# A change to a kernel

A Trainium2 kernel in raw Bass. Each change is traced through the code before it is run; then its result is given, and at the end why.

## The inputs

From the reference program:

~~~python
kernel_name = 'mk_conv_preact_d4_conv_nchw16_5314a9'
~~~

The reference program's inputs, by name, type and shape:

~~~text
x: float32 [512, 16, 64, 64]
L0_conv_digit_mean: float32 [28, 28]
L0_conv_where_w1: float32 [1369, 200]
L0_conv_where_b1: float32 [200]
L0_conv_where_w2: float32 [200, 200]
L0_conv_where_b2: float32 [200]
L0_conv_where_wloc: float32 [100, 2]
L0_conv_where_bloc: float32 [2]
L0_conv_what_w1: float32 [784, 400]
L0_conv_what_b1: float32 [400]
L0_conv_what_w2: float32 [400, 200]
L0_conv_what_b2: float32 [200]
L0_conv_what_wloc: float32 [200, 10]
L0_conv_what_bloc: float32 [10]
L0_conv_dec_w1: float32 [10, 200]
L0_conv_dec_b1: float32 [200]
L0_conv_dec_w2: float32 [200, 400]
L0_conv_dec_b2: float32 [400]
L0_conv_dec_w3: float32 [400, 784]
L0_conv_dec_b3: float32 [784]
L1_conv_w_real: float32 [16, 16, 3, 3]
L1_conv_w_imag: float32 [16, 16, 3, 3]
L1_conv_b_real: float32 [16]
L1_conv_b_imag: float32 [16]
L2_conv_K: float32 [3, 3, 16, 16]
~~~

## The kernel

This version passes the check below. Parts that the changes do not touch are left out, as marked.

~~~python
from contextlib import ExitStack
import numpy as np
import concourse.bass as bass
from concourse import mybir
F32 = mybir.dt.float32
ALU = mybir.AluOpType
ACT = mybir.ActivationFunctionType
AX = mybir.AxisListType.X
B, C, N = 512, 16, 64
S = 8
SH = S // 2
GROUPS = B // S
FR = S * C
D = 28
CO = N - D + 1
PH, XS = 3, 13
CM = PH * CO
TAPS = 15
HID = 100
# ... lines 20 to 22 left out
NA = N + 3
NH = 34
WB = 11
# ... lines 26 to 43 stand in the diff
}
# ... lines 45 to 52 left out
def constants():
# ... lines 54 to 72 left out
    ok = np.zeros((128, XS))
    for ph in range(PH):
        for x in range(XS):
            if PH * x + ph < CO:
                ok[ph * CO:(ph + 1) * CO, x] = 1
# ... lines 78 to 85 stand in the diff
            for par in range(2):
# ... lines 87 to 93 left out
    sb = np.ones((4, 2, C, 2, 2, C))
# ... lines 95 to 100 left out
def layouts(a):
# ... lines 102 to 104 left out
    for e in range(2 * TAPS):
        for ph in range(PH):
            if 0 <= e - ph < D:
# ... lines 108 to 123 stand in the diff
    t[:, 32 - D:] = a["L0_conv_what_w1"].reshape(D, D, 400)[::-1, ::-1].reshape(4, 7, D, 400).transpose(0, 2, 1, 3)
# ... lines 125 to 153 left out
    for ky in range(3):
        for kx in range(3):
            for w_ in range(6):
# ... lines 157 to 165 stand in the diff
        def sb(name, *shape):
            return ctx.enter_context(nc.sbuf_tensor(name, [128, *shape], F32))
        def view(t, off, *dims):
            row = t.shape[1]
            return bass.AP(tensor=t[:, :].tensor, offset=off, ap=[[row, 128]] + [list(d) for d in dims])
        def rows(t, p0, p1, off, *dims):
            row = t.shape[1]
            return bass.AP(tensor=t[:, :].tensor, offset=p0 * row + off, ap=[[row, p1 - p0]] + [list(d) for d in dims])
        tab = {}
# ... lines 175 to 179 left out
        raw = sb("raw", 4096)
        x1 = sb("x1", 4096)
        digit = sb("digit", S * 128)
# ... lines 183 to 189 stand in the diff
        bsmall = sb("bsmall", 320)
        PS = ctx.enter_context(nc.psum_tensor("PS", [128, 8 * 512], F32))
        def bank(b, p0, p1, off, *dims):
            return bass.AP(tensor=PS[:, :].tensor, offset=p0 * 4096 + b * 512 + off, ap=[[4096, p1 - p0]] + [list(d) for d in dims])
        WY, WX, O1, DG, NY = 0, 1792, 3840, 5632, 6528
        AA, RBX, RBY, SG = 0, 2048, 4096, 6144
# ... lines 196 to 202 stand in the diff
        YK = 0
        SQ = 0
        V2, Y2O, PRODS, OUT = 0, 2816, 2048, 3584
        BST, BMS, BRS, BNM, BTV, ES = 0, 64, 96, 128, 160, 192
# ... lines 207 to 215 left out
        def passed(eng):
            eng.sem_inc(waits_passed, 1)
        on = {n: ctx.enter_context(nc.semaphore(n)) for n in [*SIGNALS, *HALF_SIGNALS]}
        per = {**SIGNALS, **HALF_SIGNALS}
        waits_passed = ctx.enter_context(nc.semaphore("waits_passed"))
        loaded = ctx.enter_context(nc.semaphore("tables_loaded"))
# ... lines 222 to 228 stand in the diff
        @block.sync
        def _(sp):
            for n in PERSIST:
                a = src[n]
                sp.dma_start(tab[n][0:a.shape[0], :], a if len(a.shape) == 2 else a.rearrange("a b c -> a (b c)")).then_inc(loaded, 16)
# ... lines 234 to 239 stand in the diff
            for a, b in ((0, 1), (65, 68)):
# ... lines 241 to 253 stand in the diff
            def layer0_copies(a):
# ... lines 255 to 260 left out
            def layer0_profiles(a):
# ... lines 262 to 346 left out
            def half_out(t):
# ... lines 348 to 350 left out
                for s4 in range(SH):
                    dst = out[bass.ds(b0 + s4, 1)].rearrange("s (p h) (n e) m -> (s n) (p h) (e m)", h=2, e=2)
                    sp.dma_start(dst, rows(work, 32 * s4, 32 * s4 + 32, OUT, (128, 16), (1, 128))).then_inc(on["out_stored"], 16)
# ... lines 354 to 375 stand in the diff
            layer0_profiles(0)
# ... lines 377 to 395 left out
                nc.gpsimd.tensor_tensor(w, w, view(cut, RBX, (1, 2048)), ALU.mult).then_inc(on["wrx_normed"], 1)
        @block.scalar
        def _(act):
            def copy(o, i):
                return nc.scalar.activation(o, i, ACT.Copy)
# ... lines 401 to 407 left out
                nc.scalar.activation(v, v, ACT.Sqrt).then_inc(on["deviation"], 1)
# ... lines 409 to 420 stand in the diff
                nc.scalar.activation(view(small, ZT, (1, 2)), view(small, ZI, (1, 2)), ACT.Tanh).then_inc(on["where_tanh"], 1)
# ... lines 422 to 426 left out
            def layer0_profiles(a):
                act.wait_ge(on["profiles_turned"], a * per["profiles_turned"] + 1)
                copy(rows(big, 0, PROF, 0, (1, 2 * FR)), bank(2, 0, PROF, 0, (1, 2 * FR)))
                copy(rows(big, 0, 2 * D, 2 * FR, (1, FR)), bank(2, 0, 2 * D, 2 * FR, (1, FR))).then_inc(on["turned_profiles_copied"], 1)
            def layer0_cut(a):
                for k in range(8):
                    act.wait_ge(on["o1"], a * per["o1"] + k + 1)
# ... lines 434 to 444 stand in the diff
                    ins = nc.scalar.activation(rows(big, 0, HID, HW1 + FR * k, (1, FR)), bank(0, 0, HID, FR * k, (1, FR)), ACT.Relu,
# ... lines 446 to 452 left out
            def layer0_dec(a):
# ... lines 454 to 464 left out
                                               bias=rows(tab["dec_b2"], 0, HID, k, (1, 1)))
# ... lines 466 to 475 stand in the diff
                nc.scalar.activation(sq, half(i, 0, (512, 8), (1, 256)), ACT.Square).then_inc(on["b_squares"], 1)
                act.wait_ge(on["b_variance"], t * per["b_variance"] + k)
# ... lines 478 to 484 stand in the diff
                    act.wait_ge(on["dft"], t * per["dft"] + k + 1)
                    w = min(7, 32 - 7 * k) * NA
                    copy(view(work, ZZ + 7 * NA * k, (1, w)), bank(4 + k % 4, 0, 128, 0, (1, w))).then_inc(on["dft_copied"], 1)
            def half_mix(t):
                for k in range(5):
                    act.wait_ge(on["mixed"], t * per["mixed"] + k + 1)
                    m = min(7, NH - 7 * k)
                    copy(view(fcb, 7 * k, (NH, KB * SH), (1, m)), bank(4 + k % 4, 0, 128, 0, (1, KB * SH), (KB * SH, m))).then_inc(on["mixed_copied"], 1)
# ... lines 493 to 498 stand in the diff
                for k in range(6):
# ... lines 500 to 505 stand in the diff
                for k in range(4):
                    act.wait_ge(on["turned"], t * per["turned"] + k + 1)
                    copy(view(work, OUT + 512 * k, (128, 4), (64, 2), (1, 64)), bank(4 + k, 0, 128, 0, (64, 4), (256, 2), (1, 64))).then_inc(on["turned_copied"], 1)
# ... lines 509 to 549 stand in the diff
            turn(groups - 1, None)
        @block.vector
        def _(dve):
            dve.wait_ge(loaded, TABLES)
            setup = [0]
            def step(ins):
                setup[0] += 1
                ins.then_inc(mixing, 1)
                dve.wait_ge(mixing, setup[0])
# ... lines 559 to 564 left out
            step(nc.vector.tensor_tensor(tmp[2], P(1), P(5), ALU.subtract))
# ... lines 566 to 580 stand in the diff
                ins.then_inc(on["vector_link"], 1)
                dve.wait_ge(on["vector_link"], a * per["vector_link"] + links["a"])
            def blink(ins, t):
                links["b"] = links.get("b", 0) % B_LINKS + 1
                ins.then_inc(on["b_link"], 1)
                dve.wait_ge(on["b_link"], t * per["b_link"] + links["b"])
# ... lines 587 to 605 left out
            def layer0_max(a):
                dve.wait_ge(on["conv_copied"], a * per["conv_copied"] + per["conv_copied"])
# ... lines 608 to 613 stand in the diff
                dve.wait_ge(on["max_spread"], a * per["max_spread"] + 1)
# ... lines 615 to 622 stand in the diff
                                               tab["where_bloc"][:, :], ALU.mult, ALU.add).then_inc(on["where_zz"], 1)
                dve.wait_ge(on["where_tanh"], a * per["where_tanh"] + 1)
                nc.vector.tensor_scalar(view(small, TT, (1, 2)), view(small, ZT, (1, 2)), 1.0, (N - D) / 2, ALU.add, ALU.mult).then_inc(on["shift"], 1)
            def layer0_profiles(a):
# ... lines 627 to 641 left out
                    nc.vector.tensor_scalar(view(small, SS + D * ax, (1, D)), view(tab["place"], D * ax, (1, D)), t_, 0.5, ALU.subtract, ALU.subtract)
                    o = 2 * D + N * ax
                    ins = nc.vector.tensor_scalar(view(small, SS + o, (1, N)), view(tab["place"], o, (1, N)), t_, 0.5, ALU.subtract, ALU.subtract)
# ... lines 645 to 653 left out
# ... lines 654 to 667 stand in the diff
                nc.vector.tensor_tensor(dg, dg, view(small, NX, (0, 7), (1, FR)), ALU.mult).then_inc(on["digits_normed"], 1)
# ... lines 669 to 673 left out
            def layer0_dec(a):
                dve.wait_ge(on["dec_tanh"], a * per["dec_tanh"] + 1)
                sg = rows(cut, 0, S, SG, (1, D * D))
                nc.vector.tensor_scalar(sg, sg, 0.5, 0.5, ALU.mult, ALU.add).then_inc(on["dec_sig"], 1)
            def layer0_aa(a):
                dve.wait_ge(on["rec_norms_loaded"], a * per["rec_norms_loaded"] + per["rec_norms_loaded"])
                for k in range(4):
                    dve.wait_ge(on["aa"], a * per["aa"] + k + 1)
                    nc.vector.tensor_tensor(view(cut, AA + 512 * k, (1, 512)), bank(k, 0, 128, 0, (1, 512)), view(cut, RBY + 512 * k, (1, 512)), ALU.mult).then_inc(on["aa_copied"], 1)
            def normalise(t, i, k, row):
# ... lines 684 to 698 left out
                wide = lambda o: view(bsmall, o, (SH, 8), (1, SH), (0, 64))
# ... lines 700 to 717 stand in the diff
                    for j in range(2):
                        o = half(i, 512 * (2 * k + j), (1, 2), (64, SH), (2, 32))
                        ins = nc.vector.tensor_tensor(o, o, bank(4 + k, 0, 128, 256 * j, (128, 2), (32, SH), (1, 32)), ALU.add)
# ... lines 721 to 726 stand in the diff
                dve.wait_ge(on["y2_loaded"], t * per["y2_loaded"] + per["y2_loaded"])
                xh = half(i, 0, (512, 8), (1, 256))
# ... lines 729 to 732 left out
                blink(nc.vector.tensor_reduce(view(bsmall, BST, (1, 32)), view(work, 0, (64, 32), (1, 64)), AX, ALU.add), t)
# ... lines 734 to 766 stand in the diff
# ... lines 767 to 776 left out
# ... lines 777 to 786 stand in the diff
            def layer0_conv(a, j):
                pe.wait_ge(on["xd_loaded"], a * per["xd_loaded"] + per["xd_loaded"])
                for e in range(TAPS):
                    ins = mm(bank(j, 0, CM, 0, (XS, 32), (1, XS)), view(tab["toep"], CM * e, (1, CM)),
                             view(cut, 1 + 64 * 32 * j + 2 * e, (64, 32), (3, XS)), start=e == 0, stop=e == TAPS - 1)
                ins.then_inc(on["conv"], 1)
# ... lines 793 to 819 stand in the diff
                    nc.tensor.transpose(bank(2, 0, PROF, FR * j, (1, FR)), view(small, PR + PROF * j, (1, PROF)), tab["ident"][:, :])
                nc.tensor.transpose(bank(2, 0, 2 * D, 2 * FR, (1, FR)), view(small, RN, (1, 2 * D)), tab["ident"][:, :]).then_inc(on["profiles_turned"], 1)
            def layer0_cut(a):
# ... lines 823 to 825 left out
                for k in range(8):
# ... lines 827 to 830 left out
                    for j in range(16):
                        fu = 16 * t4 + j
                        q2, s_, r = fu // 32, fu // 4 % 8, fu % 4
# ... lines 834 to 836 left out
            def layer0_digits(a):
                pe.wait_ge(on["o1_copied"], a * per["o1_copied"] + per["o1_copied"])
                passed(pe)
# ... lines 840 to 849 stand in the diff
# ... lines 850 to 864 left out
            def layer0_dec(a):
# ... lines 866 to 885 left out
            def layer0_aa(a):
                pe.wait_ge(on["digit_loaded"], a * per["digit_loaded"] + per["digit_loaded"])
                pe.wait_ge(on["rec_loaded"], a * per["rec_loaded"] + per["rec_loaded"])
                for k in range(4):
                    for j in range(2):
# ... lines 891 to 920 stand in the diff
            def half_freq(t):
                pe.wait_ge(on["moments"], t * per["moments"] + 1)
# ... lines 923 to 927 left out
            def half_mix(t):
# ... lines 929 to 933 left out
                for k in range(5):
                    if k >= 4:
                        pe.wait_ge(on["mixed_copied"], t * per["mixed_copied"] + k - 3)
                    for j in range(min(7, NH - 7 * k)):
                        for par in range(2):
                            n1 = 2 * (7 * k + j) + par
# ... lines 940 to 946 left out
            def half_inverse(t):
# ... lines 948 to 953 left out
                for k in range(4):
                    for j in range(2):
# ... lines 956 to 962 stand in the diff
                tap = lambda ky: view(tab["l2_taps"], 96 * ky, (1, 96))
                for k in range(6):
# ... lines 965 to 968 left out
# ... lines 969 to 975 stand in the diff
                    if k % 2 == 0:
                        pe.wait_ge(on["gate_prod"], t * per["gate_prod"] + k // 2 + 1)
                    mm(bank(4 + k, 0, 128, 0, (1, 512)), tab["halves"][:, :], view(work, PRODS + 512 * k, (1, 512)), start=True, stop=True).then_inc(on["gate_sum"], 1)
# ... lines 979 to 983 left out
                            ins = nc.tensor.transpose(bank(4 + k, 0, 128, 256 * par + 128 * j, (1, 128)), half(i, 512 * (2 * k + j) + par, (2, 128)), tab["ident"][:, :])
                    ins.then_inc(on["turned"], 1)
# ... lines 986 to 1023 stand in the diff
            layer0_digits(0)
# ... lines 1025 to 1031 stand in the diff
            turn(groups - 1, None)
# ... lines 1033 to 1044 left out
~~~

## The check

Each version is built for the chip and then run in the instruction-level simulator with its race detector on. The run must end, and the outputs must be finite and agree with the reference within bounds. A version can fail by a data race, a semaphore race, a deadlock, NaN or inf, wrong values, a read of memory that it has not written, or a refusal by the build. The simulator fills memory that was never written with NaN and refuses most reads of bytes that still belong to an earlier tile.

## Change 1, to the kernel above

~~~diff
--- before.py
+++ after.py
@@ -26,18 +26,18 @@
 CNT = 2 * N * N
 THR = 1000.0 * float(np.finfo(np.float32).eps)
 EPS = 1e-5
-MIX_STEPS = 13
+SETUP = 26
 LINKS = 23
-B_LINKS = 22
+B_LINKS = 21
 SIGNALS = {
     "raw_loaded": 256, "squares": 1, "sums": 1, "variance": 1, "deviation": 1, "stats": 1, "xn_ready": 1,
     "vector_link": LINKS, "xd_loaded": 128, "conv": 4, "conv_copied": 4, "conv_max": 1, "max_turned": 1,
-    "max_diag": 1, "max_spread": 1, "conv_shifted": 1, "conv_exp": 1, "exp_sum": 1, "exp_sum_copied": 1,
+    "max_diag": 1, "max_spread": 1, "conv_shifted": 1, "conv_exp": 1,
     "where_h1": 1, "where_h1_copied": 1, "where_h2": 1, "where_h2_copied": 1, "where_z": 1, "where_zz": 1,
     "where_tanh": 1, "shift": 1, "profile_abs": 1, "norms": 1, "profiles_turned": 1,
     "turned_profiles_copied": 1, "rec_stored": 32, "cut_stored": 32, "cut_loaded": 64,
     "cut_norms_loaded": 128, "rec_loaded": 128, "rec_norms_loaded": 128, "wrx_normed": 1, "o1": 8,
-    "o1_copied": 8, "digits": 8, "digits_copied_a": 4, "digits_copied_v": 4, "digits_normed": 1, "what_h1": 1,
+    "o1_copied": 8, "digits": 8, "digits_copied": 8, "digits_normed": 1, "what_h1": 1,
     "what_h1_copied": 1, "what_h2": 1, "what_h2_copied": 1, "what_sum": 1, "what_z": 1, "what_z_copied": 1,
     "dec_h1": 1, "dec_h1_copied": 1, "dec_h2": 1, "dec_h2_copied": 1, "dec_out": 1, "dec_tanh": 1,
     "dec_sig": 1, "dec_stored": 16, "digit_loaded": 64, "aa": 4, "aa_copied": 4, "x1": 8, "x1_copied": 8,
@@ -78,8 +78,7 @@
     k["ok"] = ok
     k["low"] = (1 - ok[:, XS - 1:]) * -1e30
     th = 2 * np.pi * n / N
-    k["cos"] = np.broadcast_to(np.cos(th), (128, N))
-    k["sin"] = np.broadcast_to(np.sin(th), (128, N))
+    k["cos_sin"] = np.broadcast_to(np.concatenate([np.cos(th), np.sin(th)]), (128, 2 * N))
     sel = np.zeros((2, 8, 2, SH, 8, 2, SH, 32))
     for a in range(8):
         for t in range(SH):
@@ -108,16 +107,20 @@
                 for y in range(CO):
                     t[e // 2, e % 2, y:y + D, ph, y] = k[:, e - ph]
     w["toep"] = t.reshape(TAPS, 128, CM).transpose(1, 0, 2)
-    t = np.zeros((PH, CO, XS, 2 * HID), np.float32)
+    t = np.zeros((PH, CO, XS, 2 * HID + 1), np.float32)
     w1 = a["L0_conv_where_w1"].reshape(CO, CO, 2 * HID)
     for ph in range(PH):
         for x in range(XS):
             if PH * x + ph < CO:
-                t[ph, :, x] = w1[:, PH * x + ph]
-    w["where_w1"] = t.reshape(CM, XS, 2 * HID)
-    w["where_b1"] = a["L0_conv_where_b1"][None]
-    w["where_w2"] = a["L0_conv_where_w2"].reshape(2, HID, 2 * HID)[:, :, :HID].transpose(1, 0, 2)
-    w["where_b2"] = a["L0_conv_where_b2"][None, :HID]
+                t[ph, :, x, 0] = 1
+                t[ph, :, x, 1:] = w1[:, PH * x + ph]
+    w["where_w1"] = t.reshape(CM, XS, 2 * HID + 1)
+    w["where_b1"] = np.broadcast_to(a["L0_conv_where_b1"], (128, 2 * HID))
+    t = np.zeros((HID + 1, 2, HID), np.float32)
+    t[0, 0] = a["L0_conv_where_b2"][:HID]
+    t[1:, 0] = a["L0_conv_where_w2"][:HID, :HID]
+    t[:HID, 1] = a["L0_conv_where_w2"][HID:, :HID]
+    w["where_w2"] = t
     w["where_wloc"] = a["L0_conv_where_wloc"]
     w["where_bloc"] = np.broadcast_to(a["L0_conv_where_bloc"], (128, 2))
     t = np.zeros((4, 32, 7, 400), np.float32)
@@ -157,9 +160,9 @@
                 t[ky, w_ + kx, :, w_] = kw[:, ky, kx]
     w["l2_taps"] = t.reshape(3, 128, 96).transpose(1, 0, 2)
     return {n_: np.ascontiguousarray(v) for n_, v in w.items()}
-PERSIST = ["toep", "where_w1", "where_b1", "where_w2", "where_b2", "where_wloc", "where_bloc", "what_w1", "what_b1",
+PERSIST = ["toep", "where_w1", "where_w2", "where_wloc", "where_bloc", "what_w1", "what_b1",
            "what_w2", "what_b2", "what_wloc", "what_bloc", "dec_w1", "dec_b1", "dec_w2", "dec_b2", "dec_w3",
-           "l1_bias", "l2_taps", "ident", "ones", "halves", "dft", "idft", "iota", "place", "ok", "low", "cos", "sin", "sel"]
+           "l1_bias", "l2_taps", "ident", "ones", "halves", "dft", "idft", "iota", "place", "ok", "low", "cos_sin", "sel"]
 def program(nc, x, out, src, groups=GROUPS):
     ctx = ExitStack()
     with ctx:
@@ -183,7 +186,7 @@
         cut = sb("cut", 8200)
         frm = sb("frm", 4096)
         fcb = sb("fcb", KB * SH * NH)
-        small = sb("small", 1904)
+        small = sb("small", 1712)
         big = sb("big", 840)
         d2 = sb("d2", 32)
         work = sb("work", 5632)
@@ -196,7 +199,7 @@
         WRY, WRX = 0, 2048
         PR, NX, TOT, RN, SS, TMP = 0, 384, 512, 696, 880, 1064
         ST, MS, RS, NM, TV = 1248, 1312, 1344, 1376, 1408
-        PM, DGM, SR, MX, ZT, TT, ZI = 1440, 1568, 1696, 1824, 1826, 1828, 1832
+        PM, DGM, MX, ZT, TT, ZI = 1440, 1568, 1696, 1698, 1700, 1704
         HW1, HW2, HS, ZW, D1 = 0, 512, 768, 784, 792
         H1, H2 = 0, 256
         XNB, ZZ, VV = 0, 2304, 0
@@ -222,7 +225,7 @@
         zeroed = ctx.enter_context(nc.semaphore("scratch_zeroed"))
         cleared = ctx.enter_context(nc.semaphore("buffers_cleared"))
         mixing = ctx.enter_context(nc.semaphore("mix_tables_ready"))
-        TABLES = 16 * (len(PERSIST) + 3)
+        TABLES = 16 * (len(PERSIST) + 4)
         half = lambda i, off, *d: view(x1, 256 * i + off, *d)
         flat = lambda t, off, *d: bass.AP(tensor=t.tensor, offset=off, ap=[list(e) for e in d])
         block = ctx.enter_context(nc.Block())
@@ -234,6 +237,7 @@
             sp.dma_start(view(cut, 0, (1, 384)), src["taps"].rearrange("a b c -> a (b c)")).then_inc(loaded, 16)
             sp.dma_start(view(cut, 384, (1, 64)), src["sign_a"]).then_inc(loaded, 16)
             sp.dma_start(view(cut, 448, (1, 64)), src["sign_b"]).then_inc(loaded, 16)
+            sp.dma_start(view(cut, 704, (1, 2 * HID)), src["where_b1"]).then_inc(loaded, 16)
             z = src["zero"]
             for a, b in ((0, 1), (34, 38), (69, 72)):
                 sp.dma_start(zs[a:b].rearrange("a b c -> a (b c)"), z[0:b - a, :]).then_inc(zeroed, 16)
@@ -241,13 +245,13 @@
                 sp.dma_start(xs[a:b].rearrange("a b c -> a (b c)"), z[0:b - a, 0:C * SH * N]).then_inc(zeroed, 16)
             sp.dma_start(y2s[63:64].rearrange("a b c -> a (b c)"), z[0:1, 0:C * SH * N]).then_inc(zeroed, 16)
             sp.wait_ge(zeroed, 16 * 6)
-            sp.wait_ge(mixing, MIX_STEPS)
+            sp.wait_ge(mixing, SETUP)
             def layer0_load(a, first):
                 b0 = a * S if first else sp.snap(a * S)
-                if not first:
-                    sp.wait_ge(on["x1"], a * per["x1"])
-                    passed(sp)
                 for s in range(S):
+                    if not first and s % 4 == 0:
+                        sp.wait_ge(on["x1"], a * per["x1"] - 4 + s)
+                        passed(sp)
                     for u in range(2):
                         d = x[bass.ds(b0 + s, 1), 8 * u:8 * u + 8].rearrange("s c n m -> n (s c) m")
                         sp.dma_start(rows(raw, 64 * u, 64 * u + 64, 512 * s, (64, 8), (1, 64)), d).then_inc(on["raw_loaded"], 16)
@@ -354,22 +358,23 @@
             def turn(g, a):
                 for i in range(2):
                     t = g * 2 + i if isinstance(g, int) else sp.snap(g * 2 + i)
-                    if a is not None and i == 0:
+                    first, second = a is not None and i == 0, a is not None and i == 1
+                    if first:
                         layer0_load(a, False)
                     half_windows(t)
-                    if a is not None and i == 0:
+                    if second:
+                        layer0_profiles(a)
+                    half_mixed(t)
+                    if first:
                         layer0_copies(a)
-                    if a is not None and i == 1:
+                    if second:
                         layer0_rec(a)
-                    half_mixed(t)
-                    if a is not None and i == 1:
+                    half_columns(t)
+                    if second:
                         layer0_rec_norms(a)
-                    half_columns(t)
-                    if a is not None and i == 1:
+                    half_back(t)
+                    if second:
                         layer0_digit(a)
-                    half_back(t)
-                    if a is not None and i == 0:
-                        layer0_profiles(a)
                     half_out(t)
             layer0_load(0, True)
             layer0_copies(0)
@@ -409,12 +414,14 @@
             def layer0_conv(a, j):
                 act.wait_ge(on["conv"], a * per["conv"] + j + 1)
                 copy(rows(fcb, 0, CM, 32 * j, (1, 32), (FR, XS)), bank(j, 0, CM, 0, (XS, 32), (1, XS))).then_inc(on["conv_copied"], 1)
-            def layer0_where(a):
+            def layer0_exp(a):
                 act.wait_ge(on["conv_shifted"], a * per["conv_shifted"] + 1)
                 fc = rows(fcb, 0, CM, 0, (1, XS * FR))
                 nc.scalar.activation(fc, fc, ACT.Exp).then_inc(on["conv_exp"], 1)
+            def layer0_hidden(a):
                 act.wait_ge(on["where_h1"], a * per["where_h1"] + 1)
-                nc.scalar.activation(rows(big, 0, HID, H1, (1, 256)), bank(2, 0, HID, 0, (1, 256)), ACT.Relu).then_inc(on["where_h1_copied"], 1)
+                nc.scalar.activation(rows(big, 0, HID + 1, H1, (1, FR)), bank(2, 0, HID + 1, 0, (1, FR)), ACT.Relu)
+                nc.scalar.activation(rows(big, 0, HID, H1 + FR, (1, FR)), bank(2, 0, HID, FR, (1, FR)), ACT.Relu).then_inc(on["where_h1_copied"], 1)
                 act.wait_ge(on["where_h2"], a * per["where_h2"] + 1)
                 nc.scalar.activation(rows(big, 0, HID, H2, (1, FR)), bank(0, 0, HID, 0, (1, FR)), ACT.Relu).then_inc(on["where_h2_copied"], 1)
                 act.wait_ge(on["where_zz"], a * per["where_zz"] + 1)
@@ -434,11 +441,11 @@
                     u = k // 4
                     copy(rows(cut, 64 * u, 64 * u + 64, O1 + 448 * (k % 4), (1, 448)), bank(k % 4, 64 * u, 64 * u + 64, 0, (1, 448))).then_inc(on["o1_copied"], 1)
             def layer0_digits(a):
-                for k in range(0, 8, 2):
+                for k in range(8):
                     act.wait_ge(on["digits"], a * per["digits"] + k + 1)
                     for q in range(4):
-                        ins = copy(rows(cut, 32 * q, 32 * q + 32, DG + 16 * (k // 2), (1, 16), (FR, 7)), bank(k % 4, 0, 32, 7 * q, (28, 16), (1, 7)))
-                    ins.then_inc(on["digits_copied_a"], 1)
+                        ins = copy(rows(cut, 32 * q, 32 * q + 32, DG + 64 * (k % 2) + 16 * (k // 2), (1, 16), (FR, 7)), bank(k % 4, 0, 32, 7 * q, (28, 16), (1, 7)))
+                    ins.then_inc(on["digits_copied"], 1)
             def layer0_what(a):
                 act.wait_ge(on["what_h1"], a * per["what_h1"] + 1)
                 for k in range(4):
@@ -466,10 +473,9 @@
                 ins.then_inc(on["dec_h2_copied"], 1)
                 act.wait_ge(on["dec_out"], a * per["dec_out"] + 1)
                 nc.scalar.activation(rows(cut, 0, S, SG, (392, 2), (1, 392)), bank(1, 0, S, 0, (512, 2), (1, 392)), ACT.Tanh, scale=0.5).then_inc(on["dec_tanh"], 1)
-            def layer0_x1(a):
-                for k in range(8):
-                    act.wait_ge(on["x1"], a * per["x1"] + k + 1)
-                    q, hs = k % 4, k // 4
+            def layer0_x1(a, hs):
+                for q in range(4):
+                    act.wait_ge(on["x1"], a * per["x1"] + 4 * hs + q + 1)
                     copy(view(x1, 1024 * q + 256 * hs, (512, 2), (1, 256)), bank(q, 0, 128, 0, (256, 2), (1, 256))).then_inc(on["x1_copied"], 1)
             def half_squares(t, i, k):
                 sq = view(work, SQ, (256, 8), (1, 256))
@@ -478,7 +484,7 @@
                 v = view(bsmall, BRS, (1, 32))
                 nc.scalar.activation(v, v, ACT.Sqrt).then_inc(on["b_deviation"], 1)
             def half_norm1(g, t, i):
-                act.wait_ge(on["x1_copied"], g * per["x1_copied"] + per["x1_copied"])
+                act.wait_ge(on["x1_copied"], g * per["x1_copied"] + 4 * i + 4)
                 half_squares(t, i, 1)
             def half_freq(t):
                 for k in range(5):
@@ -493,6 +499,7 @@
             def half_inverse(t, i):
                 act.wait_ge(on["corr"], t * per["corr"] + 1)
                 copy(view(bsmall, ES, (1, 128)), bank(4, 0, 128, 0, (1, 128))).then_inc(on["corr_copied"], 1)
+            def half_norm2(t, i):
                 act.wait_ge(on["x2_ready"], t * per["x2_ready"] + per["x2_ready"])
                 half_squares(t, i, 2)
             def half_conv2(t, i):
@@ -500,6 +507,7 @@
                     act.wait_ge(on["conv2"], t * per["conv2"] + k + 1)
                     m = SH * min(2, WB - 2 * k)
                     copy(rows(work, 0, 96, Y2O + 512 * k, (N, m), (1, N - 1)), bank(4 + k % 4, 0, 96, 0, (N, m), (1, N - 1))).then_inc(on["conv2_copied"], 1)
+            def half_norm3(t, i):
                 act.wait_ge(on["x3_ready"], t * per["x3_ready"] + 1)
                 half_squares(t, i, 3)
             def half_out(t):
@@ -509,41 +517,52 @@
             def turn(g, a):
                 for i in range(2):
                     t = g * 2 + i if isinstance(g, int) else act.snap(g * 2 + i)
+                    first, second = a is not None and i == 0, a is not None and i == 1
                     half_norm1(g, t, i)
+                    if i == 0:
+                        layer0_x1(g, 1)
+                    if second:
+                        layer0_exp(a)
+                        layer0_hidden(a)
                     half_freq(t)
-                    if a is not None and i == 0:
+                    if first:
                         layer0_squares(a)
-                    if a is not None and i == 1:
+                    if second:
+                        layer0_profiles(a)
+                    half_mix(t)
+                    if second:
                         layer0_cut(a)
-                    half_mix(t)
-                    if a is not None and i == 0:
+                    half_inverse(t, i)
+                    half_norm2(t, i)
+                    if first:
                         act.wait_ge(on["y_stored"], t * per["y_stored"] + per["y_stored"])
-                        for j in range(4):
-                            layer0_conv(a, j)
-                    if a is not None and i == 1:
+                        layer0_conv(a, 0)
+                        layer0_conv(a, 1)
+                    if second:
                         layer0_digits(a)
                         layer0_what(a)
-                    half_inverse(t, i)
-                    if a is not None and i == 0:
-                        layer0_where(a)
-                    if a is not None and i == 1:
+                    half_conv2(t, i)
+                    if second:
                         layer0_dec(a)
-                    half_conv2(t, i)
-                    if a is not None and i == 0:
-                        layer0_profiles(a)
+                    if first:
+                        layer0_conv(a, 2)
+                    half_norm3(t, i)
+                    if first:
+                        layer0_conv(a, 3)
+                    if second:
+                        layer0_x1(a, 0)
                     half_out(t)
-                if a is not None:
-                    layer0_x1(a)
             layer0_squares(0)
             for j in range(4):
                 layer0_conv(0, j)
-            layer0_where(0)
+            layer0_exp(0)
+            layer0_hidden(0)
             layer0_profiles(0)
             layer0_cut(0)
             layer0_digits(0)
             layer0_what(0)
             layer0_dec(0)
-            layer0_x1(0)
+            layer0_x1(0, 0)
             if groups > 1:
                 with act.Fori(0, groups - 1) as g:
                     turn(g, act.snap(g + 1))
@@ -566,15 +585,18 @@
             step(nc.vector.tensor_tensor(tmp[2], tmp[2], sb_, ALU.mult))
             mw = view(mix_w, 0, (64, N), (1, 64))
             t1 = view(frm, 0, (64, N), (1, 64))
-            ang = lambda n: view(tab[n], 0, (1, N), (0, 64))
+            ang = lambda j: view(tab["cos_sin"], N * j, (1, N), (0, 64))
             over = lambda j: view(cut, 512 + 64 * j, (0, N), (1, 64))
-            step(nc.vector.tensor_tensor(mw, ang("cos"), over(1), ALU.mult))
+            step(nc.vector.tensor_tensor(mw, ang(0), over(1), ALU.mult))
             step(nc.vector.tensor_tensor(mw, mw, over(0), ALU.add))
-            step(nc.vector.tensor_tensor(t1, ang("sin"), over(2), ALU.mult))
+            step(nc.vector.tensor_tensor(t1, ang(1), over(2), ALU.mult))
             step(nc.vector.tensor_tensor(mw, mw, t1, ALU.add))
             for j, (p, s_, c_) in enumerate(((0, sa, -1), (1, sb_, -1), (4, sa, -1), (5, sb_, 1))):
                 step(nc.vector.scalar_tensor_tensor(view(mix_e, 64 * j, (1, 64)), P(p), c_ / N, s_, ALU.mult, ALU.mult))
-            assert setup[0] == MIX_STEPS
+            for X in range(XS):
+                w = rows(tab["where_w1"], 0, CM, (2 * HID + 1) * X + 1, (1, 2 * HID))
+                step(nc.vector.scalar_tensor_tensor(w, rows(cut, 0, CM, 704, (1, 2 * HID)), rows(tab["ok"], 0, CM, X, (1, 1)), w, ALU.mult, ALU.add))
+            assert setup[0] == SETUP
             links = {}
             def link(ins, a):
                 links["a"] = links.get("a", 0) % LINKS + 1
@@ -608,6 +630,7 @@
                 last = rows(fcb, 0, CM, FR * (XS - 1), (1, FR))
                 link(nc.vector.tensor_scalar(last, last, rows(tab["ok"], 0, CM, XS - 1, (1, 1)), rows(tab["low"], 0, CM, 0, (1, 1)), ALU.mult, ALU.add), a)
                 nc.vector.tensor_reduce(rows(small, 0, CM, PM, (1, FR)), rows(fcb, 0, CM, 0, (1, FR), (FR, XS)), AX, ALU.max).then_inc(on["conv_max"], 1)
+            def layer0_shift(a):
                 dve.wait_ge(on["max_turned"], a * per["max_turned"] + 1)
                 link(nc.vector.tensor_reduce(view(small, MX, (1, 1)), bank(0, 0, 128, 0, (1, CM)), AX, ALU.max), a)
                 nc.vector.tensor_scalar(view(small, DGM, (1, 128)), tab["ident"][:, :], view(small, MX, (1, 1)), None, ALU.mult).then_inc(on["max_diag"], 1)
@@ -615,8 +638,6 @@
                 fc = rows(fcb, 0, CM, 0, (FR, XS), (1, FR))
                 nc.vector.tensor_tensor(fc, fc, bank(1, 0, CM, 0, (0, XS), (1, FR)), ALU.subtract).then_inc(on["conv_shifted"], 1)
             def layer0_where(a):
-                dve.wait_ge(on["exp_sum"], a * per["exp_sum"] + 1)
-                nc.vector.tensor_copy(rows(small, 0, 1, SR, (1, FR)), bank(0, 0, 1, 0, (1, FR))).then_inc(on["exp_sum_copied"], 1)
                 dve.wait_ge(on["where_z"], a * per["where_z"] + 1)
                 link(nc.vector.reciprocal(view(small, MX, (1, 1)), bank(1, 0, 128, 2, (1, 1))), a)
                 nc.vector.scalar_tensor_tensor(view(small, ZI, (1, 2)), bank(1, 0, 128, 0, (1, 2)), view(small, MX, (1, 1)),
@@ -654,14 +675,7 @@
                 link(nc.vector.reciprocal(v(TOT), v(TOT)), a)
                 nc.vector.tensor_tensor(v(RN), v(TOT), v(TMP), ALU.mult).then_inc(on["norms"], 1)
             def layer0_digits(a):
-                for k in range(1, 8, 2):
-                    dve.wait_ge(on["digits"], a * per["digits"] + k + 1)
-                    for q in range(4):
-                        ins = nc.vector.tensor_copy(rows(cut, 32 * q, 32 * q + 32, DG + 64 + 16 * (k // 2), (1, 16), (FR, 7)),
-                                                    bank(k % 4, 0, 32, 7 * q, (28, 16), (1, 7)))
-                    ins.then_inc(on["digits_copied_v"], 1)
-                dve.wait_ge(on["digits_copied_v"], a * per["digits_copied_v"] + per["digits_copied_v"])
-                dve.wait_ge(on["digits_copied_a"], a * per["digits_copied_a"] + per["digits_copied_a"])
+                dve.wait_ge(on["digits_copied"], a * per["digits_copied"] + per["digits_copied"])
                 dve.wait_ge(on["cut_norms_loaded"], a * per["cut_norms_loaded"] + per["cut_norms_loaded"])
                 dg = view(cut, DG, (FR, 7), (1, FR))
                 link(nc.vector.tensor_tensor(dg, dg, view(cut, NY, (FR, 7), (1, FR)), ALU.mult), a)
@@ -700,18 +714,19 @@
                 blink(nc.vector.tensor_tensor(dst, source, wide(BRS), ALU.mult), t)
                 nc.vector.tensor_tensor(dst, dst, wide(BNM), ALU.add).then_inc(on["b_xn_ready"], 1)
             def half_norm1(g, t, i):
-                dve.wait_ge(on["x1_copied"], g * per["x1_copied"] + per["x1_copied"])
+                dve.wait_ge(on["x1_copied"], g * per["x1_copied"] + 4 * i + 4)
                 normalise(t, i, 1, NA)
                 dve.wait_ge(on["b_xn_ready"], t * per["b_xn_ready"] + 1)
-                xn = view(work, XNB, (NA, 32), (1, 64))
+                xn = lambda n1: view(work, XNB + n1, (NA, 32), (1, 32))
+                v = lambda o: view(bsmall, o, (1, 32))
+                nc.vector.tensor_tensor(v(BTV), v(BST), v(BRS), ALU.mult)
                 dve.wait_ge(on["out_stored"], t * per["out_stored"] + 16)
-                for j, n in enumerate(("cos", "sin")):
-                    p = view(work, ZZ, (64, 32), (1, 64))
-                    blink(nc.vector.tensor_tensor(p, xn, view(tab[n], 0, (0, 32), (1, 64)), ALU.mult), t)
-                    ins = nc.vector.tensor_reduce(view(work, XNB + N + 1 + j, (NA, 32)), p, AX, ALU.add)
-                    if j == 0:
-                        blink(ins, t)
-                nc.vector.tensor_reduce(view(work, XNB + N, (NA, 32)), xn, AX, ALU.add).then_inc(on["moments"], 1)
+                fold = view(work, ZZ, (32, 32), (1, 32))
+                blink(nc.vector.tensor_tensor(fold, xn(0), xn(32), ALU.subtract), t)
+                prods = view(work, ZZ + 1024, (1024, 2), (32, 32), (1, 32))
+                blink(nc.vector.tensor_tensor(prods, view(work, ZZ, (0, 2), (32, 32), (1, 32)), view(tab["cos_sin"], 0, (N, 2), (0, 32), (1, 32)), ALU.mult), t)
+                nc.vector.tensor_reduce(view(work, XNB + N + 1, (1, 2), (NA, 32)), prods, AX, ALU.add)
+                nc.vector.scalar_tensor_tensor(view(work, XNB + N, (NA, 32)), v(BNM), float(N), v(BTV), ALU.mult, ALU.add).then_inc(on["moments"], 1)
             def half_inverse(t, i):
                 for k in range(4):
                     dve.wait_ge(on["idft"], t * per["idft"] + k + 1)
@@ -721,6 +736,7 @@
                     ins.then_inc(on["x2_ready"], 1)
                 dve.wait_ge(on["x2_ready"], t * per["x2_ready"] + per["x2_ready"])
                 normalise(t, i, 2, N)
+            def half_edge(t):
                 dve.wait_ge(on["v2_loaded"], t * per["v2_loaded"] + per["v2_loaded"])
                 nc.vector.memset(rows(work, 0, 96, Y2O + N - 1, (N, WB * SH)), 0.0).then_inc(on["edge_cleared"], 1)
             def half_layer3(t, i):
@@ -734,33 +750,42 @@
                 for j in range(2):
                     nc.vector.tensor_tensor(view(work, PRODS + 1024 * j, (64, 16), (1, 64)), view(work, 1024 * j, (64, 16), (1, 64)),
                                             view(bsmall, BST + 16 * (1 - j), (1, 16), (0, 64)), ALU.mult).then_inc(on["gate_prod"], 1)
+            def half_gate(t, i):
                 for k in range(4):
                     dve.wait_ge(on["gate_sum"], t * per["gate_sum"] + k + 1)
                     o = view(work, 512 * k, (1, 512))
                     nc.vector.scalar_tensor_tensor(o, bank(4 + k, 0, 128, 0, (1, 512)), 0.0, o, ALU.is_gt, ALU.mult).then_inc(on["gated"], 1)
                 dve.wait_ge(on["gated"], t * per["gated"] + per["gated"])
+                xh = half(i, 0, (512, 8), (1, 256))
                 nc.vector.tensor_tensor(xh, xh, view(work, 0, (256, 8), (1, 256)), ALU.add).then_inc(on["added"], 1)
             def turn(g, a):
                 for i in range(2):
                     t = g * 2 + i if isinstance(g, int) else dve.snap(g * 2 + i)
+                    first, second = a is not None and i == 0, a is not None and i == 1
                     half_norm1(g, t, i)
-                    if a is not None and i == 0:
+                    if first:
                         layer0_norm(a)
-                    if a is not None and i == 1:
+                    if second:
+                        layer0_where(a)
+                        layer0_profiles(a)
+                    half_inverse(t, i)
+                    if second:
                         layer0_digits(a)
                         layer0_what(a)
-                    half_inverse(t, i)
-                    if a is not None and i == 0:
-                        layer0_max(a)
-                        layer0_where(a)
-                        layer0_profiles(a)
-                    if a is not None and i == 1:
+                    half_edge(t)
+                    if second:
                         layer0_dec(a)
                     half_layer3(t, i)
-                    if a is not None and i == 1:
+                    if first:
+                        layer0_max(a)
+                    if second:
                         layer0_aa(a)
+                    half_gate(t, i)
+                    if first:
+                        layer0_shift(a)
             layer0_norm(0)
             layer0_max(0)
+            layer0_shift(0)
             layer0_where(0)
             layer0_profiles(0)
             layer0_digits(0)
@@ -777,10 +802,9 @@
         def _(pe):
             mm = nc.tensor.matmul
             pe.wait_ge(loaded, TABLES)
-            pe.wait_ge(mixing, MIX_STEPS)
+            pe.wait_ge(mixing, SETUP)
             pe.wait_ge(cleared, 4)
             fc = lambda X: rows(fcb, 0, CM, FR * X, (1, FR))
-            sr = rows(small, 0, 1, SR, (1, FR))
             def layer0_stats(a):
                 pe.wait_ge(on["sums"], a * per["sums"] + 1)
                 mm(bank(3, 0, 128, 0, (1, 64)), tab["halves"][:, :], view(small, ST, (1, 64)), start=True, stop=True).then_inc(on["stats"], 1)
@@ -793,27 +817,22 @@
             def layer0_max(a):
                 pe.wait_ge(on["conv_max"], a * per["conv_max"] + 1)
                 nc.tensor.transpose(bank(0, 0, 128, 0, (1, CM)), rows(small, 0, CM, PM, (1, FR)), rows(tab["ident"], 0, CM, 0, (1, CM))).then_inc(on["max_turned"], 1)
+            def layer0_spread(a):
                 pe.wait_ge(on["max_diag"], a * per["max_diag"] + 1)
                 mm(bank(1, 0, CM, 0, (1, FR)), view(tab["ones"], 0, (1, CM)), view(small, DGM, (1, FR)), start=True, stop=True).then_inc(on["max_spread"], 1)
             def layer0_where(a):
                 pe.wait_ge(on["conv_exp"], a * per["conv_exp"] + 1)
-                for X in range(XS):
-                    ins = mm(bank(0, 0, 1, 0, (1, FR)), rows(tab["ok"], 0, CM, X, (1, 1)), fc(X), start=X == 0, stop=X == XS - 1)
-                ins.then_inc(on["exp_sum"], 1)
-                for h in range(2):
+                for m, at in ((HID + 1, 0), (HID, HID + 1)):
                     for X in range(XS):
-                        mm(bank(2, 0, HID, FR * h, (1, FR)), rows(tab["where_w1"], 0, CM, 2 * HID * X + HID * h, (1, HID)), fc(X), start=X == 0, stop=False)
-                    if h == 0:
-                        pe.wait_ge(on["exp_sum_copied"], a * per["exp_sum_copied"] + 1)
-                    ins = mm(bank(2, 0, HID, FR * h, (1, FR)), rows(tab["where_b1"], 0, 1, HID * h, (1, HID)), sr, start=False, stop=True)
+                        ins = mm(bank(2, 0, m, FR if at else 0, (1, FR)), rows(tab["where_w1"], 0, CM, (2 * HID + 1) * X + at, (1, m)), fc(X), start=X == 0, stop=X == XS - 1)
                 ins.then_inc(on["where_h1"], 1)
                 pe.wait_ge(on["where_h1_copied"], a * per["where_h1_copied"] + 1)
-                for h in range(2):
-                    mm(bank(0, 0, HID, 0, (1, FR)), rows(tab["where_w2"], 0, HID, HID * h, (1, HID)), rows(big, 0, HID, H1 + FR * h, (1, FR)), start=h == 0, stop=False)
-                mm(bank(0, 0, HID, 0, (1, FR)), tab["where_b2"][0:1, :], sr, start=False, stop=True).then_inc(on["where_h2"], 1)
+                for h, m in ((0, HID + 1), (1, HID)):
+                    ins = mm(bank(0, 0, HID, 0, (1, FR)), rows(tab["where_w2"], 0, m, HID * h, (1, HID)), rows(big, 0, m, H1 + FR * h, (1, FR)), start=h == 0, stop=h == 1)
+                ins.then_inc(on["where_h2"], 1)
                 pe.wait_ge(on["where_h2_copied"], a * per["where_h2_copied"] + 1)
                 mm(bank(1, 0, 128, 0, (1, 2)), rows(big, 0, HID, H2, (1, FR)), tab["where_wloc"][0:HID, :], start=True, stop=True)
-                mm(bank(1, 0, 128, 2, (1, 1)), sr, rows(tab["ones"], 0, 1, 0, (1, 1)), start=True, stop=True).then_inc(on["where_z"], 1)
+                mm(bank(1, 0, 128, 2, (1, 1)), rows(big, 0, 1, H1, (1, FR)), rows(tab["ones"], 0, 1, 0, (1, 1)), start=True, stop=True).then_inc(on["where_z"], 1)
             def layer0_profiles(a):
                 pe.wait_ge(on["norms"], a * per["norms"] + 1)
                 for j in range(2):
@@ -840,10 +859,7 @@
                 for k in range(8):
                     u, t4 = k % 2, k // 2
                     if k >= 4:
-                        if u == 0:
-                            pe.wait_ge(on["digits_copied_a"], a * per["digits_copied_a"] + k // 2 - 1)
-                        else:
-                            pe.wait_ge(on["digits_copied_v"], a * per["digits_copied_v"] + k // 2 - 1)
+                        pe.wait_ge(on["digits_copied"], a * per["digits_copied"] + k - 3)
                         passed(pe)
                     for j in range(16):
                         fu = 16 * t4 + j
@@ -891,30 +907,33 @@
                         s_ = 2 * k + j
                         ins = mm(bank(k, 0, 128, 256 * j, (1, 256)), view(digit, 128 * s_, (1, 128)), view(frm, WRY + 256 * s_, (1, 256)), start=j == 0, stop=True, skip_group_check=True)
                     ins.then_inc(on["aa"], 1)
-            def layer0_x1(a):
-                pe.wait_ge(on["aa_copied"], a * per["aa_copied"] + per["aa_copied"])
-                pe.wait_ge(on["wrx_normed"], a * per["wrx_normed"] + 1)
-                for hs in range(2):
-                    for q in range(4):
-                        u = q // 2
-                        if hs:
-                            pe.wait_ge(on["x1_copied"], a * per["x1_copied"] + q + 1)
-                        for j in range(2):
-                            for s4 in range(4):
-                                s_ = 4 * hs + s4
-                                mm(bank(q, 0, 128, 256 * j + 64 * s4, (1, 64)),
-                                   rows(raw, 64 * u, 64 * u + 64, 512 * s_ + 256 * (q % 2) + 128 * j, (1, 128)),
-                                   rows(tab["ident"], 64 * u, 64 * u + 64, 64 * u, (1, 64)), start=j == 0 and s4 == 0, stop=False, skip_group_check=True)
-                    for s4 in range(4):
-                        for r in range(4):
-                            for q in range(4):
-                                s_ = 4 * hs + s4
-                                j, h = r // 2, r % 2
-                                ins = mm(bank(q, 64 * h, 64 * h + 64, 256 * j + 64 * s4, (1, 64)),
-                                         rows(frm, 32 * q, 32 * q + 32, WRX + 64 * (4 * s_ + r), (1, 64)),
-                                         rows(cut, 32 * q, 32 * q + 32, AA + 64 * (4 * s_ + r), (1, 64)), start=False, stop=True, skip_group_check=True)
-                                if s4 == 3 and r == 3:
-                                    ins.then_inc(on["x1"], 1)
+            def layer0_x_turned(a, hs):
+                for q in range(4):
+                    u = q // 2
+                    if hs:
+                        pe.wait_ge(on["x1_copied"], a * per["x1_copied"] + q + 1)
+                    for j in range(2):
+                        for s4 in range(4):
+                            s_ = 4 * hs + s4
+                            mm(bank(q, 0, 128, 256 * j + 64 * s4, (1, 64)),
+                               rows(raw, 64 * u, 64 * u + 64, 512 * s_ + 256 * (q % 2) + 128 * j, (1, 128)),
+                               rows(tab["ident"], 64 * u, 64 * u + 64, 64 * u, (1, 64)), start=j == 0 and s4 == 0, stop=False, is_transpose=True, skip_group_check=True)
+            def layer0_x1(a, hs):
+                if hs == 0:
+                    pe.wait_ge(on["aa_copied"], a * per["aa_copied"] + per["aa_copied"])
+                    passed(pe)
+                    pe.wait_ge(on["wrx_normed"], a * per["wrx_normed"] + 1)
+                    passed(pe)
+                for s4 in range(4):
+                    for r in range(4):
+                        for q in range(4):
+                            s_ = 4 * hs + s4
+                            j, h = r // 2, r % 2
+                            ins = mm(bank(q, 64 * h, 64 * h + 64, 256 * j + 64 * s4, (1, 64)),
+                                     rows(frm, 32 * q, 32 * q + 32, WRX + 64 * (4 * s_ + r), (1, 64)),
+                                     rows(cut, 32 * q, 32 * q + 32, AA + 64 * (4 * s_ + r), (1, 64)), start=False, stop=True, skip_group_check=True)
+                            if s4 == 3 and r == 3:
+                                ins.then_inc(on["x1"], 1)
             def half_stats(t, k):
                 pe.wait_ge(on["b_sums"], t * per["b_sums"] + k)
                 mm(bank(7, 0, 128, 0, (1, 64)), tab["ones"][:, :], view(bsmall, BST, (1, 64)), start=True, stop=True).then_inc(on["b_stats"], 1)
@@ -956,7 +975,6 @@
                         mm(bank(4 + k, 0, 128, 256 * j, (1, 256)), tab["idft"][:, :], view(work, YK + 2 * SH * NH * (2 * k + j), (NH, 2 * SH), (1, 32)),
                            start=j == 0, stop=False, skip_group_check=True)
                     mm(bank(4 + k, 0, 128, 0, (1, 512)), view(bsmall, ES, (1, 128)), view(tab["sel"], 512 * k, (1, 512)), start=False, stop=True, skip_group_check=True).then_inc(on["idft"], 1)
-                half_stats(t, 2)
             def half_conv2(t):
                 pe.wait_ge(on["v2_loaded"], t * per["v2_loaded"] + per["v2_loaded"])
                 pe.wait_ge(on["b_xn_ready"], t * per["b_xn_ready"] + 2)
@@ -969,7 +987,6 @@
                     mm(bank(b, 0, 96, 0, (1, N * m)), tap(1), view(work, v, (1, N * m)), start=True, stop=False, skip_group_check=True)
                     mm(bank(b, 0, 96, 1, (N, m), (1, N - 1)), tap(0), view(work, v, (N, m), (1, N - 1)), start=False, stop=False, skip_group_check=True)
                     mm(bank(b, 0, 96, 0, (N, m), (1, N - 1)), tap(2), view(work, v + 1, (N, m), (1, N - 1)), start=False, stop=True, skip_group_check=True).then_inc(on["conv2"], 1)
-                half_stats(t, 3)
             def half_gate(t, i):
                 pe.wait_ge(on["b_xn_ready"], t * per["b_xn_ready"] + 3)
                 for k in range(4):
@@ -986,38 +1003,54 @@
             def turn(g, a):
                 for i in range(2):
                     t = g * 2 + i if isinstance(g, int) else pe.snap(g * 2 + i)
+                    first, second = a is not None and i == 0, a is not None and i == 1
+                    if i == 0:
+                        layer0_x_turned(g, 1)
                     half_stats(t, 1)
+                    if i == 0:
+                        layer0_x1(g, 1)
+                    if second:
+                        layer0_where(a)
                     half_freq(t)
-                    if a is not None and i == 0:
+                    if first:
                         layer0_stats(a)
-                    if a is not None and i == 1:
+                    if second:
+                        layer0_profiles(a)
+                    half_mix(t)
+                    if second:
                         layer0_cut(a)
-                    half_mix(t)
-                    if a is not None and i == 0:
-                        for j in range(4):
-                            layer0_conv(a, j)
-                    if a is not None and i == 1:
+                    half_inverse(t)
+                    half_stats(t, 2)
+                    if first:
+                        layer0_conv(a, 0)
+                        layer0_conv(a, 1)
+                    if second:
                         layer0_digits(a)
                         layer0_what(a)
-                    half_inverse(t)
-                    if a is not None and i == 0:
+                    half_conv2(t)
+                    if first:
+                        layer0_conv(a, 2)
+                    if second:
+                        layer0_dec(a)
+                    half_stats(t, 3)
+                    if first:
+                        layer0_conv(a, 3)
+                    if second:
+                        layer0_aa(a)
+                    half_gate(t, i)
+                    if first:
                         layer0_max(a)
-                        layer0_where(a)
-                    if a is not None and i == 1:
-                        layer0_dec(a)
-                    half_conv2(t)
-                    if a is not None and i == 0:
-                        layer0_profiles(a)
-                    half_gate(t, i)
-                    if a is not None and i == 1:
-                        layer0_aa(a)
+                    if second:
+                        layer0_x_turned(a, 0)
+                        layer0_x1(a, 0)
                     half_turn(t, i)
-                if a is not None:
-                    layer0_x1(a)
+                    if first:
+                        layer0_spread(a)
             layer0_stats(0)
             for j in range(4):
                 layer0_conv(0, j)
             layer0_max(0)
+            layer0_spread(0)
             layer0_where(0)
             layer0_profiles(0)
             layer0_cut(0)
@@ -1025,7 +1058,8 @@
             layer0_what(0)
             layer0_dec(0)
             layer0_aa(0)
-            layer0_x1(0)
+            layer0_x_turned(0, 0)
+            layer0_x1(0, 0)
             if groups > 1:
                 with pe.Fori(0, groups - 1) as g:
                     turn(g, pe.snap(g + 1))
~~~

### Trace

**Step 1. The diff in order.**
- Constants: `SETUP = 26` replaces 13, `B_LINKS` 22 to 21. `exp_sum` and its copy signal are dropped, and one `digits_copied` of 8 replaces two of 4.
- Tables: `cos_sin` merges two. `where_w1` gains a leading ones column per X, `where_b1` becomes 128 rows, and `where_w2` holds b2 in row 0. `PERSIST` follows.
- `small` shrinks to 1712, and `MX`, `ZT`, `TT`, `ZI` move.
- SP: `where_b1` goes to cut 704..903, raw reload is split by halves, and the turn is reordered.
- ACT: `layer0_where` is split, all digit copies move here, `layer0_x1(a, hs)` takes a half, and the turn is reordered.
- DVE: 13 bias steps, folded moments, split max/shift and gate, no digit copies.
- PE: merged where matmuls, and `layer0_x1` split into `layer0_x_turned` (banks 0..3, `is_transpose=True`) and `layer0_x1` (the `aa_copied` and `wrx_normed` waits and accumulation). The turn is reordered.

**Step 2. Setup counts.** Thirteen old steps plus `for X in range(XS)` with 13 make 26, as asserted. Three loads plus one make `len(PERSIST) + 4`. `over(j)` reaches 512+64·2+63 = 703, and the bias lies at 704..903, so the two are apart.

**Step 3. Where-network algebra.** Does the bias keep its scale? Column 0 of `where_w1` is 1 on valid columns, so bank 2 row 0 is the exp sum. The step adds b1 times `ok` to columns 1..200. Hidden values are therefore w·e + b1·sum. Row 0 passes Relu unchanged, being positive, and meets b2 in `t[0, 0]`. The second chunk takes column 101 on, 100 wide, which ends at 201. `where_z` takes the sum from `rows(big, 0, 1, H1, (1, FR))`. The numbers agree.

**Step 4. `small`.** `DGM` ends at 1696, `MX` is 1696, `ZT` 1698..1699, `TT` 1700..1701, `ZI` 1704..1705. All are under 1712.

**Step 5. Moments.** With th = 2πn/64, the value at n+32 is the negative, so x[n]−x[n+32] against the first 32 entries is right. Products occupy 3328..5375 of `work`, under 5632, after the `out_stored` wait. The link count drops from three to two per half, which matches 21. The plain sum is BST·BRS + 64·BNM, right if BST still holds row sums; part of `normalise` is left out. `BTV` is written before two waited links, so it has completed by the final read.

**Step 6. Digits.** For k = 1 the ACT destination is DG+64, and for k = 7 it is DG+64+48, as DVE had. PE at k = 4 waits for 1 and at k = 7 for 4, which frees bank k % 4 each time. DVE waits for all 8.

**Step 7. Raw reload.** At a = 1, s = 0 waits x1 ≥ 4 and s = 4 waits ≥ 8. The first four increments come from hs = 0, which reads samples 0..3. The halves match.

**Step 8. The second x1 half carried into the next turn.** `layer0_x_turned(g, 1)` waits `x1_copied` ≥ 8g+q+1 before touching bank q, so the hs = 0 copies are out. ACT performs `layer0_x1(g, 1)` before `layer0_squares(a)`. Half 1 waits for 8g+8, which is met. The squares-to-sums link behind `layer0_stats` on bank 3 is in lines left out.

**Step 9. `fcb` across halves.** Conv results now live until `layer0_where` in half 1. PE reads them before `half_freq` and `half_mix`, and ACT overwrites only after `mixed`, which PE raises later. This closes by PE order.

**Step 10. The first x1 half.** Banks 0..3 hold the `aa` results when `layer0_x_turned(a, 0)` begins. Who orders DVE's reads of them before the new writes? DVE reads:
`nc.vector.tensor_tensor(view(cut, AA + 512 * k, (1, 512)), bank(k, 0, 128, 0, (1, 512)), ...).then_inc(on["aa_copied"], 1)`, each after `aa` reaches k+1.

The old `layer0_x1` opened with `pe.wait_ge(on["aa_copied"], a * per["aa_copied"] + per["aa_copied"])`, before any transposing matmul. That wait now stands in the new `layer0_x1` under `if hs == 0:`. The writing lines are in `layer0_x_turned`, whose only wait is under `if hs:`. For hs = 0 it issues matmuls to `bank(q, 0, 128, 256 * j + 64 * s4, (1, 64))` with none.

Prologue, a = 0: PE runs `layer0_aa(0)`, `layer0_x_turned(0, 0)`, `layer0_x1(0, 0)`. After the `aa` matmul into bank 3 raises `aa` to 4, PE may write bank 0, then 1, 2, 3. DVE's read of bank 3 can start only at `aa` = 4, the moment PE is free to go on. Nothing makes PE wait for `aa_copied` 1..4 before these writes.

Could an operand wait hold it? The transposes read `raw` and `ident`, both ready long before. In the looped turn, `half_gate` lies between, but its printed waits are `b_xn_ready` + 3 and `gate_prod`, both raised in `half_layer3`, which DVE runs before `layer0_aa`. `gate_sum` is an increment, and DVE's `half_gate` comes after its `aa` copies without PE waiting for it there.

So the write over bank k and the DVE read of it are unordered. The Trainium skill's PSUM page says two engines on one bank and quadrant at once are not arbitrated and collide, and that a semaphore must guard by bank. The later wait in `layer0_x1` comes too late.

**Step 11. Remaining places.** fp32 transposes followed by accumulation: the first has start=True, clearing bits, and the others overwrite clear columns. The PSUM page says an fp32 transpose sets bits, so the WRX matmuls add. Cyclic waits: the order where, profiles, cut, digits, what, dec, aa is the same on ACT, PE and DVE, and SP issues their loads in that order; no cycle shows. The uses of `waits_passed` are left out.

**Step 12. Weighing.** The unordered bank overwrite appears already in the prologue, on every schedule, because no semaphore path exists; DVE's `aa` product takes time while PE proceeds at once. Corrupted AA values would follow, but the race detector meets the pair first. Forecast: a data race on banks 0..3 between PE's first transposes and DVE's `aa` reads.

Verdict before the run: it fails with a data race (chance of passing: 4 in 100).

### Result

The version failed with a data race.

~~~text
PsumBankConflict: PSUM bank conflict (core 0): DVE READ(PS) and the earlier PE WRITE(PS) both use PSUM bank 0, partitions 0-31, and nothing orders them: the earlier instruction is PE instruction #422 and engine DVE is only synchronized with PE instructions through #410.
Prior Instruction I-2720 :  PE Matmult out=[dt.float32@PS_set+320:[[4096, 128], [1, 64]]] in=[dt.float32@t_ident_set:[[128, 64], [1, 64]], dt.float32@raw_set+640:[[4096, 64], [1, 128]]] start_tensor_calc=False stop_tensor_calc=False is_transpose=True tile_size=(64, 128) tile_position=(0, 0) 
Current Instruction I-1514 : DVE TensorTensor wait:S[aa]>=1 out=[dt.float32@cut_set:[[8200, 128], [1, 512]]] in=[dt.float32@PS_set:[[4096, 128], [1, 512]], dt.float32@cut_set+4096:[[8200, 128], [1, 512]]] op=AluOpType.mult  update:S[aa_copied]++1
~~~

## Trying a fix

Step 10 found this fault: PE instruction #422, an `is_transpose` write at bank 0 offset 320 (q = 0, j = 1, s4 = 1), meets DVE's `aa`>=1 product read. PE must wait for `aa_copied` in `layer0_x_turned`, where the banks are first overwritten.

~~~diff
--- before.py
+++ after.py
@@ -909,4 +909,7 @@
                     ins.then_inc(on["aa"], 1)
             def layer0_x_turned(a, hs):
+                if hs == 0:
+                    pe.wait_ge(on["aa_copied"], a * per["aa_copied"] + per["aa_copied"])
+                    passed(pe)
                 for q in range(4):
                     u = q // 2
@@ -921,6 +924,4 @@
             def layer0_x1(a, hs):
                 if hs == 0:
-                    pe.wait_ge(on["aa_copied"], a * per["aa_copied"] + per["aa_copied"])
-                    passed(pe)
                     pe.wait_ge(on["wrx_normed"], a * per["wrx_normed"] + 1)
                     passed(pe)
~~~

All four DVE reads now precede the first transpose, and the same wait still precedes the accumulation that reads AA. `passed(pe)` moves along, so its count is unchanged. No cycle arises, since DVE runs `layer0_aa` before its `half_gate` and waits there for nothing from the moved transposes. The remaining risk is a second fault in the reordered turns, above all reuse of `frm` or `cut` around the carried x1 half, in lines left out. Chance of passing: 66 in 100.

The patched version passed the check.

The pass confirms that PE now has an order behind DVE's `aa` reads; the patched version was not run on a chip. It cures the fault, with more order than needed: bank q needs only q + 1 counts of `aa_copied`, yet all four are awaited before bank 0. That gives up the overlap of transposes into banks 0 to 2 with DVE's later reads. The branch for hs = 1 has its own wait.

## Why change 1 failed

The deciding rule is the one on the Trainium skill's PSUM page: engines that share a bank and quadrant need a semaphore, since the hardware does not arbitrate. Before the change, the whole-count `aa_copied` wait at the head of `layer0_x1` stood in front of each of its matmuls and protected these banks. A chip could raise `PSUM_COLLISION` or feed wrong products into `AA`; not run.

The trace in hindsight. The forecast was right, and step 10 decided it.

Step 11 says more than the print shows. Its order "where, profiles, cut, digits, what, dec, aa" is the same on ACT, PE and DVE only for the calls that each has: ACT's turn has no aa and DVE's no cut. "SP issues their loads in that order" cannot be read off: SP's turn calls `layer0_load` and `layer0_copies` in half 0 and `layer0_profiles`, `layer0_rec`, `layer0_rec_norms`, `layer0_digit` in half 1, and the bodies of the last five are left out. "The uses of `waits_passed` are left out" is too broad: increments through `passed` are printed in several places, though no wait on it is.

Step 5 rested partly on the left-out part of `normalise`, step 8 on left-out squares links. The patched version's pass settles the doubts about `BST` and about deadlock in the simulator only.

To carry over. When a function is split so that its PSUM writes and its opening wait land in different parts, check that each first write to a bank is still ordered, by a wait of its own or through other waits, after the other engine's last access to the same bank and quadrant.
